# A change to a kernel

A Trainium2 kernel in raw Bass. Each change is traced through the code before it is run; then its result is given, and at the end why.

## The inputs

From the reference program:

~~~python
kernel_name = 'mk_flamingo_gated_d2_seqx_r4_350b77'
~~~

The reference program's inputs, by name, type and shape:

~~~text
x: float32 [8, 112, 256]
ctx_1024: float32 [8, 375, 256]
g_xattn: float32 [2]
g_ffn: float32 [2]
L0_xattn_gamma_x: float32 [256]
L0_xattn_beta_x: float32 [256]
L0_xattn_gamma_l: float32 [256]
L0_xattn_beta_l: float32 [256]
L0_xattn_Wq: float32 [256, 512]
L0_xattn_Wkv: float32 [256, 1024]
L0_xattn_Wo: float32 [512, 256]
L0_ffn_gate_w: float32 [256, 8]
L0_ffn_bias: float32 [8]
L0_ffn_up_w: float32 [8, 256, 1024]
L0_ffn_up_b: float32 [8, 1024]
L0_ffn_down_w: float32 [8, 1024, 256]
L0_ffn_down_b: float32 [8, 256]
L0_ffn_sw_up: float32 [256, 1024]
L0_ffn_sb_up: float32 [1024]
L0_ffn_sw_down: float32 [1024, 256]
L0_ffn_sb_down: float32 [256]
L1_xattn_Wq: float32 [256, 256]
L1_xattn_bq: float32 [256]
L1_xattn_Wk: float32 [256, 256]
L1_xattn_bk: float32 [256]
L1_xattn_Wv: float32 [256, 256]
L1_xattn_bv: float32 [256]
L1_xattn_Wo: float32 [256, 256]
L1_xattn_bo: float32 [256]
L1_ffn_sim_matrix: float32 [256, 16]
L1_ffn_gates: float32 [16]
L1_ffn_q_proj: float32 [16, 256, 64]
L1_ffn_k_proj: float32 [16, 256, 64]
L1_ffn_v_proj: float32 [16, 256, 64]
L1_ffn_o_proj: float32 [16, 64, 256]
~~~

## The kernel

This version passes the check below. Parts that the changes do not touch are left out, as marked.

~~~python
from contextlib import ExitStack
import numpy as np
import concourse.bass as bass
from concourse import mybir
F32 = mybir.dt.float32
F32R = mybir.dt.float32r
ALU = mybir.AluOpType
ACT = mybir.ActivationFunctionType
AX = mybir.AxisListType.X
P = 128
B, TQ, D = 8, 112, 256
TK = 375
TOK = B * TQ
KC = D // P
CR = TK // 3
# ... lines 16 to 23 left out
H1, DH1 = 16, 16
E1, DH2 = 16, 64
EPS = 1e-5
GA = 5
def positive(v):
    return not isinstance(v, int) or v > 0
def hold(eng, waits_seen):
    eng.sem_inc(waits_seen, 1)
def build(nc, a, out, xs, ys):
    ctx = ExitStack()
    with ctx:
# ... lines 35 to 38 left out
        ps = ctx.enter_context(nc.psum_tensor("ps", [P, 8, 512], F32))
# ... lines 40 to 43 left out
        headmask = sb("headmask", [P, 8])
# ... lines 45 to 50 left out
        xn = sb("xn", [TQ, B, D])
        xnT = sb("xnT", [P, KC, TOK])
# ... lines 53 to 60 left out
        negmax = sb("negmax", [P, 4])
# ... lines 62 to 74 left out
        before = sb("before", [TQ, TQ])
# ... lines 76 to 89 left out
        w1 = sb("w1", [P, 4, KC, D])
        b1 = sb("b1", [P, 2, KC])
# ... lines 92 to 129 left out
        (kT, vc, vm_0, vm_1, qt, qm_1, probs1, pT1,
         ) = layout(0, [P, B, KC, TK], [CR, B, 3, D], [CR, 3, H1, 32], [CR, 3, H1, 32], [P, KC, TQ],
                    [P, H1, TQ], [TQ, 4, TK], [CR, 8, 3 * TQ])
        qm_0 = OT[:, 2:4, :].rearrange("p c q -> p (c q)").rearrange("p (h q) -> p h q", h=H1)
        vm, qm = (vm_0, vm_1), (qm_0, qm_1)
        NEAR = 5
        near = wbuf0[:, 0:NEAR * KC * TK].rearrange("p (b c k) -> p b c k", b=NEAR, c=KC)
        (far,) = layout(19024, [P, B - NEAR, KC, TK])
# ... lines 138 to 164 left out
        s_xt, s_xte = sem("xn_transposed"), sem("xnT_ready")
# ... lines 166 to 169 left out
        def ring(tag):
            return {n: sem(f"{tag}_{n}") for n in (
                "t1", "q", "k", "v", "t1e", "qe", "ke", "ve", "s", "max", "exp", "rinv",
                "norm", "pt", "pte", "pv", "ote")}
        L0, L1 = ring("l0"), ring("l1")
        s_qt = sem("l1_q_biased")
# ... lines 176 to 178 left out
        s_res1, s_stat1, s_rstd1, s_sq1, s_glog, s_glogd = (sem("l1_rows_" + n) for n in (
# ... lines 180 to 204 left out
        (s_xb, s_m, s_mx, s_qkv, s_qk, s_qkTe, s_sc, s_scm, s_nm, s_ex, s_ri, s_p2, s_p2e, s_o, s_att, s_mixd, s_mt,
         s_mte) = (sem("f_" + n) for n in (
             "xb", "qkv_products", "mix_step", "qkv_ready", "qk_transposed", "qkT_ready", "scores", "masked", "max",
             "exp", "rinv", "p_transposed", "pT_ready", "o", "att", "mixed", "mix_transposed", "mixT_ready"))
# ... lines 209 to 212 left out
        def _(sp):
# ... lines 214 to 226 left out
            small = [
                (gate[:, :], a["gate"].rearrange("(a n) -> a n", a=1).broadcast_to([P, 4])),
                (headmask[:, :], a["headmask"]), (iota[:, :], a["iota"]), (causal[:, :], a["causal"]),
# ... lines 230 to 235 left out
                (b1[:, :, :].rearrange("p a c -> p (a c)"), a["bqk"]),
# ... lines 237 to 246 left out
            for k, name in enumerate(("w1q", "w1k", "w1v", "w1o")):
                sp.dma_start(w1[:, k], a[name].rearrange("(c p) n -> p c n", p=P)).then_inc(s_w1, 16)
# ... lines 249 to 301 left out
        def _(pool):
# ... lines 303 to 320 left out
            def ctx_norm(n, p, late=False):
# ... lines 322 to 327 left out
                if positive(n - 1):
# ... lines 329 to 334 left out
            def latents(n, p):
                if positive(n - 1):
                    pool.wait_ge(L0["v"], (n - 1) * 4)
                pool.tensor_copy(kvin[p][:, :, TK:NK0], xnT[:, :, bass.ds(n * TQ, TQ)]).then_inc(s_lat, 1)
# ... lines 339 to 341 left out
            pool.wait_ge(s_xte, B)
# ... lines 343 to 359 left out
            for k in range(2):
                for b in range(B):
                    pool.indirect_dma_start(
                        out=xs, out_offset=bass.IndirectOffsetOnAxis(ap=sloti[:, k * B + b:k * B + b + 1], axis=0),
                        in_=xn[:, b, :], in_offset=None).then_inc(s_scat, 16)
# ... lines 365 to 390 left out
            def spread(n):
# ... lines 392 to 394 left out
                if n >= 2:
                    pool.wait_ge(L1["pv"], (n - 1) * 4)
                src = vc[:, n].rearrange("p j (g o d) -> p j g o d", o=2, d=DH1)
                dst = vm[n % 2].rearrange("p j (g o) d -> p j g o d", o=2)
                bias = bv[0:CR, :].rearrange("p (g o d) -> p g o d", o=2, d=DH1)
                for j in range(3):
                    for o in (0, 1):
                        ins = pool.tensor_tensor(dst[:, j, :, o, 16 * o:16 * o + 16], src[:, j, :, o, :], bias[:, :, o, :],
# ... lines 403 to 408 left out
            def norms(taken, lo, hi):
                pool.wait_ge(s_glogd, taken)
                pool.tensor_tensor(rn2[:, lo:hi], n2[:, lo:hi], phalf[0:TQ, 0:hi - lo], ALU.pow).then_inc(s_gpow, 1)
            def q_heads(n):
                if n >= 2:
                    pool.wait_ge(L1["s"], (n - 1) * H1)
                for c in range(KC):
                    pool.wait_ge(s_qt, n * KC + c + 1)
                    pool.tensor_tensor(qm[n % 2][:, 8 * c:8 * c + 8, :],
                                       qt[:, c, :].unsqueeze(1).broadcast_to([P, 8, TQ]),
                                       headmask[:, :].unsqueeze(2).broadcast_to([P, 8, TQ]), ALU.mult).then_inc(L1["qe"], 1)
# ... lines 420 to 422 left out
            for n in range(1, B):
# ... lines 424 to 429 left out
                if n == 6:
                    norms(GA, 0, GA)
            def f_rows(n):
                pool.wait_ge(s_xte, 3 * B + n + 1)
                if n >= 2:
                    pool.wait_ge(s_m, (n - 1) * 8)
                pool.tensor_copy(xb[n % 2], xnT[:, :, n * TQ:(n + 1) * TQ]).then_inc(s_xb, 1)
# ... lines 437 to 439 left out
            norms(B, GA, B)
# ... lines 441 to 443 left out
        def _(act):
            def xnT_out(k, scale, bias):
                for t in range(B):
                    act.wait_ge(s_xt, k * B + t + 1)
                    for c in range(KC):
                        src = ps[:, t, c * TQ:(c + 1) * TQ]
                        dst = xnT[:, c, t * TQ:(t + 1) * TQ]
                        if scale is None:
                            ins = act.activation(dst, src, ACT.Copy)
                        else:
                            ins = act.activation(dst, src, ACT.Identity, scale=affine[:, scale, c:c + 1],
                                                 bias=affine[:, bias, c:c + 1])
                    ins.then_inc(s_xte, 1)
            act.wait_ge(s_const, 16 * N_CONST)
            def l0_t1(n, p):
                for c in range(KC):
                    act.wait_ge(L0["t1"], n * KC + c + 1)
                    if c == 0 and positive(n - 1):
                        act.wait_ge(L0["v"], (n - 1) * 4)
                    act.activation(kvin[p][:, c, 0:TK], ps[:, l0_bank("t1", n, c), 0:TK], ACT.Identity,
                                   scale=affine[:, 0, c:c + 1], bias=affine[:, 1, c:c + 1]).then_inc(L0["t1e"], 1)
            def l0_q(n, p):
                for k in range(2):
                    act.wait_ge(L0["q"], n * 2 + k + 1)
                    if k == 0 and positive(n - 1):
                        act.wait_ge(L0["s"], (n - 1) * H0)
                    bank = l0_bank("q", n, k)
                    act.activation(qaug[p][:, 4 * k:4 * k + 4, :].rearrange("p h q -> p (h q)"),
                                   ps[:, bank, 0:4 * TQ], ACT.Copy, scale=qsign[:, 0:1]).then_inc(L0["qe"], 1)
            def l0_v(n, p, j):
                act.wait_ge(L0["v"], n * 4 + j + 1)
                if j == 0 and positive(n - 1):
                    act.wait_ge(L0["pv"], (n - 1) * H0 // 2)
                act.activation(v0[p][:, j, :], ps[0:KP0, l0_bank("v", n, j), :], ACT.Copy).then_inc(L0["ve"], 1)
            def l0_exp(n, h):
                g = n * H0 + h
                act.wait_ge(L0["max"], g + 1)
                if positive(g - 3):
                    act.wait_ge(L0["pt"], g - 3)
                act.activation(probs[:, h % 4, 0:NK0], ps[0:TQ, h % 2, 0:NK0], ACT.Exp, bias=negmax[0:TQ, h % 2:h % 2 + 1],
                               accum_out=rsum[0:TQ, h % 4:h % 4 + 1]).then_inc(L0["exp"], 1)
# ... lines 485 to 495 left out
            def l0_x(n):
                act.wait_ge(s_xt, B + n + 1)
                act.activation(xnT[:, :, n * TQ:(n + 1) * TQ],
                               ps[:, l0_bank("x", n, 0), 0:KC * TQ].rearrange("p (c q) -> p c q", c=KC), ACT.Copy)\
                   .then_inc(s_xte, 1)
            def l0_r(n):
                act.wait_ge(s_rz, n + 1)
                act.activation(rt[:, 1, n * E0:(n + 1) * E0], rt[:, 0, n * E0:(n + 1) * E0], ACT.Exp, scale=-1.0)\
                   .then_inc(s_rexp, 1)
            def l0_batch(n, p, nxt):
                for h in range(H0):
# ... lines 507 to 511 left out
                    if n == 0 and h == 6:
                        act.wait_ge(s_small, 16 * N_SMALL)
                        act.activation(tgate[:, :], gate[:, :], ACT.Tanh).then_inc(s_tanh, 1)
                        act.activation(sgate[:, :], gates[:, :], ACT.Exp, scale=-1.0).then_inc(s_sge, 1)
                    if nxt:
# ... lines 517 to 535 left out
            def sh_gelu(u):
# ... lines 537 to 540 left out
                act.activation(hs[:, u % 4, :], ps[:, u % 2, 0:4 * TQ], ACT.Gelu, bias=upb[:, m:m + 1]).then_inc(s_gelu, 1)
# ... lines 542 to 558 left out
            for i in range(NTILE):
# ... lines 560 to 562 left out
                for m in range(FM):
                    if m % 4 == 0:
                        act.wait_ge(s_eup, 2 * i + m // 4 + 1)
                    act.activation(he[:, i % 2, m, :], ps[:, 2 * (i % 2) + m // 4, (m % 4) * SLOT:(m % 4 + 1) * SLOT],
                                   ACT.Gelu, bias=bt[:, i % 3, m:m + 1]).then_inc(s_egelu, 1)
            def kv_out(n):
                for k in range(KC):
                    act.wait_ge(s_kv, 4 * n + k + 1)
                    act.activation(kT[:, n, k, :], ps[:, k, 0:TK], ACT.Identity, bias=b1[:, 1, k:k + 1]).then_inc(s_kve, 1)
                act.wait_ge(s_kv, 4 * n + 3)
                act.activation(vc[:, n, 0:2, :].rearrange("p j d -> p (j d)"), ps[0:CR, 2, :], ACT.Copy).then_inc(s_kve, 1)
                act.wait_ge(s_kv, 4 * n + 4)
# ... lines 575 to 581 stand in the diff
                kv_out(n)
                for t in L1_ROWS[n]:
                    rowsT_out(t)
            def l1_exp(n, h):
                g = n * H1 + h
                act.wait_ge(L1["max"], g + 1)
                if positive(g - 3):
# ... lines 589 to 595 stand in the diff
                if g >= 8:
                    act.wait_ge(L1["pv"], g // 4 - 1)
                act.activation(pT1[:, g % 8, :], ps[0:CR, 2, 0:3 * TQ], ACT.Copy).then_inc(s_pta, 1)
            def l1_x(n):
                act.wait_ge(s_xt, 3 * B + n + 1)
                act.activation(xnT[:, :, n * TQ:(n + 1) * TQ], ps[:, 5, 0:KC * TQ].rearrange("p (c q) -> p c q", c=KC),
                               ACT.Copy).then_inc(s_xte, 1)
                act.wait_ge(s_xte, 3 * B + n + 1)
                act.activation(xsq[:, :, n * TQ:(n + 1) * TQ], xnT[:, :, n * TQ:(n + 1) * TQ], ACT.Square)\
                   .then_inc(s_sq1, 1)
            def gate_exp(k):
# ... lines 607 to 623 stand in the diff
                if step == 1:
                    act.wait_ge(s_qk, n + 1)
                    act.activation(qkT, ps[0:DH2, 4, 0:2 * TQ].rearrange("p (a q) -> p a q", a=2), ACT.Copy)\
                       .then_inc(s_qkTe, 1)
                if step == 2:
                    act.wait_ge(s_nm, n + 1)
                    act.activation(pr2, scm, ACT.Exp, bias=am[:, 0:1], accum_out=am[:, 1:2]).then_inc(s_ex, 1)
# ... lines 631 to 638 left out
            for n in range(B):
                for step in (1, 2, 4, 7):
                    f_att(n, step)
                    if n == 1 and step == 1:
                        gate_exp(1)
        @block.vector
        def _(dve):
# ... lines 646 to 650 left out
            def ctx_stats(n, p):
                dve.wait_ge(s_cx[p], (n // 2 + 1) * 16 if isinstance(n, int) else n * 8 + (8 if p else 16))
                if positive(n):
# ... lines 654 to 669 left out
            def tile_norm(k, src, last=True):
                dve.wait_ge(s_rstd, k + 1)
                dve.wait_ge(s_stat, k + 1)
                for t in range(B):
                    ins = dve.tensor_scalar(xn[:, t, :], src[:, t, :], mv[:, t, 0:1], rstd[:, t:t + 1],
# ... lines 675 to 679 left out
            def residual(k, g, bias):
                dve.wait_ge(s_tanh, 1)
                for t in range(B):
                    dve.wait_ge(s_op, k * B + t + 1)
                    src = ps[0:TQ, t, 0:D]
                    if bias is not None:
                        link(dve.tensor_tensor(xn[:, t, :], src, bias[0:TQ, :], ALU.add))
                        src = xn[:, t, :]
# ... lines 688 to 694 left out
            tile_stats(xn)
            tile_norm(1, xn)
            ctx_stats(1, 1)
            dve.wait_ge(s_const, 16 * N_CONST)
            def l0_k(n, p, m):
                dve.wait_ge(L0["k"], n * 4 + m + 1)
                if m == 0 and positive(n - 1):
# ... lines 702 to 705 left out
                    h = 2 * m + half
                    dve.tensor_tensor(kaug[p][0:64, h, 0:NK0], src, cos_t[64 * half:64 * half + 64, :], ALU.mult)
                    ins = dve.tensor_tensor(kaug[p][64:128, h, 0:NK0], src, sin_t[64 * half:64 * half + 64, :], ALU.mult)
                ins.then_inc(L0["ke"], 1)
            def softmax_max(L, g, h, n):
# ... lines 711 to 716 stand in the diff
                dve.reciprocal(rinv[0:TQ, r:r + 1], rsum[0:TQ, r:r + 1]).then_inc(L["rinv"], 1)
                dve.wait_ge(L["rinv"], g + 1)
                dve.tensor_scalar(buf[:, r, 0:n], buf[:, r, 0:n], rinv[0:TQ, r:r + 1], None, ALU.mult)\
                   .then_inc(L["norm"], 1)
            def l0_rows(n):
# ... lines 722 to 729 left out
            def l0_norm(n):
                dve.wait_ge(s_brstd, n + 1)
                dve.tensor_scalar(xn[:, n, :], x[:, n, :], mv[:, n, 0:1], rstd[:, n:n + 1], ALU.subtract, ALU.mult)\
# ... lines 733 to 739 left out
            def l0_batch(n, p, nxt, stats):
                for h in range(H0):
                    softmax_max(L0, n * H0 + h, h, NK0)
                    if n >= 2 and h == 4:
                        l0_logits(n - 2)
                    if nxt and h >= 4:
                        l0_k(n + 1, 1 - p, h - 4)
                    if h >= 1 or positive(n):
# ... lines 748 to 764 left out
            def bc(v, n):
                return v.unsqueeze(2).broadcast_to([v.shape[0], v.shape[1], n])
            def bcm(v, m):
                return v.unsqueeze(1).broadcast_to([v.shape[0], m, v.shape[1]])
# ... lines 769 to 773 left out
            def first_largest(view, m, oh, work, iota_v, top, val, idx):
                link(dve.tensor_reduce(top, view, AX, ALU.max))
                link(dve.tensor_tensor(work, view, bc(top, m), ALU.is_lt))
                link(dve.tensor_scalar(work, work, 1000.0, None, ALU.mult))
                link(dve.tensor_tensor(work, work, iota_v, ALU.add))
                link(dve.tensor_reduce(idx, work, AX, ALU.min))
                link(dve.tensor_tensor(oh, work, bc(idx, m), ALU.is_equal))
            io8 = bcm(iota[0:TQ, 0:E0], B)
# ... lines 782 to 792 left out
            dve.tensor_tensor(wtok[:, :, 0:E0], rv(10), bc(rs1[:, 5, :], E0), ALU.mult).then_inc(s_route, 1)
# ... lines 794 to 796 left out
            link(dve.tensor_tensor(cmp7[:, :, 0:7], bc(cnt, 7), bcm(edges[:, :], E0), ALU.is_gt))
            link(dve.tensor_reduce(ex[:, 0, :], cmp7[:, :, 0:7], AX, ALU.add))
            link(dve.tensor_tensor(cmp7[:, :, :], bcm(ex[:, 0, :], E0), lower[:, :].rearrange("p (a b) -> p a b", a=E0),
                                   ALU.mult))
            link(dve.tensor_reduce(ex[:, 1, :], cmp7[:, :, :], AX, ALU.add))
            link(dve.scalar_tensor_tensor(ex[:, 2, :], ex[:, 0, :], float(SLOT), ex[:, 1, :], ALU.mult, ALU.add))
            sv = slots[:, :].rearrange("p (t e) -> p t e", t=B)
            link(dve.tensor_tensor(sv, rk[:, 0:B * E0].rearrange("p (t e) -> p t e", t=B), bcm(ex[:, 1, :], B), ALU.add))
            link(dve.tensor_tensor(rt[:, 5, :], rt[:, 4, :], slots[:, :], ALU.mult))
            link(dve.tensor_tensor(rt[:, 8, :], rt[:, 7, :], slots[:, :], ALU.mult))
            link(dve.tensor_reduce(slotf[:, 0:B], rv(5), AX, ALU.add))
            link(dve.tensor_reduce(slotf[:, B:], rv(8), AX, ALU.add))
            dve.tensor_copy(sloti[:, :], slotf[:, :]).then_inc(s_idx, 1)
            link(dve.tensor_tensor(own[:, :, :], bcm(ex[0:1, 2, :], NTILE), bc(firsts[:, :], E0), ALU.is_le))
            link(dve.tensor_reduce(ownf[:, 0:NTILE], own[:, :, :], AX, ALU.add))
# ... lines 812 to 854 left out
            def rows_norm(t):
                dve.wait_ge(s_mrstd, t // 2 + 1)
                dve.tensor_scalar(xn[:, t, :], x[:, t, :], mv[:, t, 0:1], rstd[:, t:t + 1], ALU.subtract, ALU.mult)\
                   .then_inc(s_xn, 1)
            for b in range(B):
# ... lines 860 to 863 left out
                link(dve.tensor_reduce(rs1[:, 0, b:b + 1], acc[:, b, :], AX, ALU.max, apply_absolute_value=True))
# ... lines 865 to 872 left out
                if b % 2:
                    ins.then_inc(s_mstat, 1)
                if b >= 3 and b % 2:
                    rows_norm(b - 3)
                    rows_norm(b - 2)
# ... lines 878 to 894 stand in the diff
                    dve.wait_ge(L1["pv"], g // 4 - 1)
                dve.tensor_copy(pT1[:, g % 8, :], ps[0:CR, 3, 0:3 * TQ]).then_inc(s_ptv, 1)
            def l1_rows(n):
                dve.wait_ge(s_op, B + n + 1)
                link(dve.tensor_tensor(xn[:, n, :], ps[0:TQ, 5, 0:D], bo[0:TQ, :], ALU.add))
                dve.scalar_tensor_tensor(x[:, n, :], xn[:, n, :], tgate[0:TQ, 1:2], x[:, n, :], ALU.mult, ALU.add)\
                   .then_inc(s_res1, 1)
                dve.wait_ge(s_res1, n + 1)
                link(dve.bn_stats(st6[:, n, :], x[:, n, :]))
                dve.bn_aggr(mv[:, n, :], st6[:, n, :]).then_inc(s_stat1, 1)
            def l1_norm(n):
                dve.wait_ge(s_rstd1, n + 1)
                dve.tensor_scalar(xn[:, n, :], x[:, n, :], mv[:, n, 0:1], rstd[:, n:n + 1], ALU.subtract, ALU.mult)\
                   .then_inc(s_xn, 1)
            def l1_logits(n):
                dve.wait_ge(s_glog, n + 1)
                if n == 0:
                    dve.tensor_copy(n2[:, B:], ps[0:TQ, 5, 32:32 + E1])
                dve.tensor_copy(n2[:, n:n + 1], ps[0:TQ, 5, E1:E1 + 1])
                dve.tensor_copy(g1[:, 0, n * E1:(n + 1) * E1], ps[0:TQ, 5, 0:E1]).then_inc(s_glogd, 1)
            def gate_const():
                dve.wait_ge(s_sge, 1)
                dve.wait_ge(s_gpow, 1)
                dve.tensor_scalar(sgate[:, :], sgate[:, :], 1.0, None, ALU.add)
                link(dve.tensor_scalar(n2[:, B:], rn2[:, B:], 1e-12, None, ALU.max))
                dve.reciprocal(gates[:, :], sgate[:, :])
                link(dve.reciprocal(rn2[:, B:], n2[:, B:]))
            def gate_part(part, lo, hi):
                m = hi - lo
                def gr(k):
                    return g1[:, k, lo * E1:hi * E1]
                def gv(k):
                    return gr(k).rearrange("p (b e) -> p b e", b=m)
                io16 = bcm(iota[0:TQ, :], m)
                if part == 0:
                    dve.wait_ge(s_gpow, 2 if lo == 0 else 3)
                    link(dve.tensor_scalar(n2[:, lo:hi], rn2[:, lo:hi], 1e-12, None, ALU.max))
                    link(dve.reciprocal(rn2[:, lo:hi], n2[:, lo:hi]))
                    link(dve.tensor_tensor(gv(0), gv(0), bc(rn2[:, lo:hi], E1), ALU.mult))
                    link(dve.tensor_tensor(gv(0), gv(0), bcm(rn2[:, B:], m), ALU.mult))
                    link(dve.tensor_tensor(gv(0), gv(0), bcm(gates[0:TQ, :], m), ALU.subtract))
                if part == 1:
                    first_largest(gv(0), E1, gv(4), gv(5), io16, gs[:, 0, lo:hi], None, gs[:, 1, lo:hi])
                if part == 2:
                    link(dve.scalar_tensor_tensor(gr(6), gr(4), -8.0, gr(0), ALU.mult, ALU.add))
                    first_largest(gv(6), E1, gv(7), gv(8), io16, gs[:, 2, lo:hi], None, gs[:, 3, lo:hi])
                if part == 3:
                    link(dve.tensor_tensor(gr(9), gr(4), gr(7), ALU.add))
                    link(dve.tensor_scalar(gs[:, 4, lo:hi], gs[:, 0, lo:hi], 0.0, None, ALU.is_le))
                    link(dve.tensor_tensor(gv(9), gv(9), bc(gs[:, 4, lo:hi], E1), ALU.mult))
                    link(dve.tensor_scalar(gr(10), gr(0), 0.0, None, ALU.is_gt))
                    link(dve.tensor_tensor(gr(9), gr(9), gr(10), ALU.add))
                    link(dve.tensor_scalar(gr(11), gr(0), 0.0, None, ALU.max))
                    link(dve.tensor_scalar(gs[:, 5, lo:hi], gs[:, 0, lo:hi], 0.0, None, ALU.max))
                    dve.tensor_tensor(gv(1), gv(11), bc(gs[:, 5, lo:hi], E1), ALU.subtract).then_inc(s_gz, 1)
                if part == 4:
                    dve.wait_ge(s_gexp, 1 if lo == 0 else 2)
                    link(dve.tensor_tensor(gr(3), gr(2), gr(9), ALU.mult))
                    link(dve.tensor_reduce(gs[:, 1, lo:hi], gv(3), AX, ALU.add))
                    link(dve.reciprocal(gs[:, 2, lo:hi], gs[:, 1, lo:hi]))
                    link(dve.tensor_tensor(rw[:, lo:hi, :], gv(3), bc(gs[:, 2, lo:hi], E1), ALU.mult))
            def l1_sums(n):
                dve.wait_ge(L1["exp"], (n + 1) * H1)
                if n:
                    dve.wait_ge(s_rT, n)
                dve.reciprocal(rinv1[:, :], rsum1[:, n % 2, :]).then_inc(s_rall, 1)
                dve.wait_ge(s_rall, n + 1)
                dve.tensor_copy(rwide[:, :, :], bc(rinv1[:, :], DH1)).then_inc(s_rw1, 1)
            def l1_ot(n):
                dve.wait_ge(L1["pv"], (n + 1) * 4)
                dve.wait_ge(s_rT, n + 1)
                dve.tensor_copy(rinvT[:, :], ps[:, 4, KC * TQ:2 * KC * TQ]).then_inc(s_rTe, 1)
# ... lines 967 to 996 stand in the diff
            def rwe(n, e):
                return rw[:, n, e:e + 1]
            def f_mix(n, p, g):
                dve.wait_ge(s_m, n * 8 + g + 1)
                if g:
                    dve.wait_ge(s_mx, n * 8 + g)
                for o, m in ((0, mix0), (1, mix1)):
                    src = ps[0:TQ, g % 4, o * 192:o * 192 + 192]
                    if g == 0:
                        if o == 0:
                            if positive(n):
# ... lines 1008 to 1015 left out
            def f_att(n, p, step):
                if step == 2:
# ... lines 1018 to 1021 left out
                    dve.tensor_reduce(am[:, 0:1], scm, AX, ALU.max, negate=True).then_inc(s_nm, 1)
# ... lines 1023 to 1025 left out
                if step == 5:
# ... lines 1027 to 1030 left out
                    dve.tensor_tensor(mixed, bcm(att, E1),
                                      bc(rw[:, n, :], DH2), ALU.mult)\
# ... lines 1033 to 1037 left out
            l1_logits(6)
            f_mix(0, 0, 0)
            l1_rows(7)
            for g in range(1, 4):
                f_mix(0, 0, g)
            l1_norm(7)
            for g in range(4, 8):
                f_mix(0, 0, g)
            for n in range(1, B):
                for g in range(8):
                    f_mix(n, n % 2, g)
                    if n == 1 and g == 0:
                        l1_logits(7)
                    f_att(n - 1, (n - 1) % 2, g)
                    if n == 1 and g in (3, 5, 7):
                        gate_part((g - 3) // 2, GA, B)
                    if n == 2 and g in (1, 3):
                        gate_part(3 + g // 2, GA, B)
            for g in range(8):
                f_att(7, 1, g)
                if g in (2, 3, 5):
                    f_out((2, 3, 5).index(g))
# ... lines 1060 to 1062 left out
        def _(pe):
            def T(dst, src, k):
                return pe.transpose(dst, src, ident[0:k, 0:k])
            def xn_T(k, j):
                for t in range(B):
                    pe.wait_ge(s_xn, j * B + t + 1)
                    for c in range(KC):
                        ins = T(ps[:, t, c * TQ:(c + 1) * TQ], xn[:, t, c * P:(c + 1) * P], TQ)
                    ins.then_inc(s_xt, 1)
            pe.wait_ge(s_const, 16 * N_CONST)
            def l0_t1(n, p):
                pe.wait_ge(s_hat, n + 1)
                for c in range(KC):
                    bank = l0_bank_free("t1", n, c)
                    for t in range(3):
                        ins = T(ps[:, bank, t * CR:(t + 1) * CR], hat[p][:, t, c * P:(c + 1) * P], CR)
                    ins.then_inc(L0["t1"], 1)
            def l0_bank_free(kind, n, j):
                i = L0_SEQ.index((kind, n, j))
                if i >= 3:
# ... lines 1083 to 1085 left out
                    elif was == "x":
                        pe.wait_ge(s_xte, B + m + 1)
                    elif was == "r":
# ... lines 1089 to 1092 left out
            def l0_q(n, p):
                pe.wait_ge(s_lat, n + 1)
                for k in range(2):
                    bank = l0_bank_free("q", n, k)
                    for h in range(4):
                        for c in range(KC):
                            ins = pe.matmul(ps[:, bank, h * TQ:(h + 1) * TQ], wq[:, c, 4 * k + h, :],
                                            kvin[p][:, c, TK:NK0], start=(c == 0), stop=(c == KC - 1))
# ... lines 1101 to 1119 left out
            def l0_x(n):
                pe.wait_ge(s_xn, B + n + 1)
                bank = l0_bank_free("x", n, 0)
                for c in range(KC):
                    ins = T(ps[:, bank, c * TQ:(c + 1) * TQ], xn[:, n, c * P:(c + 1) * P], TQ)
                ins.then_inc(s_xt, 1)
            def l0_r(n):
                if n == 0:
                    pe.wait_ge(s_small, 16 * N_SMALL)
                pe.wait_ge(s_xte, B + n + 1)
                bank = l0_bank_free("r", n, 0)
                for c in range(KC):
                    ins = pe.matmul(ps[0:TQ, bank, 0:E0], xnT[:, c, n * TQ:(n + 1) * TQ], gw[:, c, :],
                                    start=(c == 0), stop=(c == KC - 1))
                ins.then_inc(s_rlog, 1)
            def l0_s(n, p, h):
                g = n * H0 + h
                if h == 0:
                    pe.wait_ge(L0["qe"], (n + 1) * 2)
                    pe.wait_ge(L0["ke"], (n + 1) * 4)
                if positive(g - 1):
                    pe.wait_ge(L0["exp"], g - 1)
                pe.matmul(ps[0:TQ, h % 2, 0:NK0], qaug[p][:, h, :], kaug[p][:, h, 0:NK0], start=True, stop=True)\
                  .then_inc(L0["s"], 1)
            def l0_pt(g, h):
                pe.wait_ge(L0["norm"], g + 1)
                if positive(g - 1):
                    pe.wait_ge(L0["pte"], g - 1)
                for j in range(4):
                    ins = T(ps[0:KP0, 2 + h % 2, j * TQ:(j + 1) * TQ], probs[:, h % 4, j * KP0:(j + 1) * KP0], TQ)
                ins.then_inc(L0["pt"], 1)
            def l0_pv(n, h):
# ... lines 1152 to 1157 left out
                for j in range(4):
                    for k in (0, 1):
                        ins = pe.matmul(ps[64 * k:64 * k + 64, 4, (h // 2) * TQ:(h // 2 + 1) * TQ],
                                        v0[p][:, j, (h + k) * DH0:(h + k + 1) * DH0],
                                        pT[:, (g + k) % 4, j * TQ:(j + 1) * TQ], start=(j == 0), stop=(j == 3),
                                        tile_position=(0, 64 * k))
                ins.then_inc(L0["pv"], 1)
            def l0_batch(n, p, nxt):
                for h in range(H0):
# ... lines 1167 to 1169 left out
                    if nxt:
# ... lines 1171 to 1176 left out
                    if nxt and h >= 4:
# ... lines 1178 to 1182 left out
                    if h % 2 == 0:
                        if h >= 4:
                            l0_pv(n, h - 4)
                        elif n:
# ... lines 1187 to 1190 left out
            pe.wait_ge(s_xte, B)
# ... lines 1192 to 1197 left out
            def sh_up(u):
# ... lines 1199 to 1201 left out
                for c in range(KC):
                    ins = pe.matmul(ps[:, u % 2, 0:4 * TQ], sw_u[:, c, m * P:(m + 1) * P],
                                    xnT[:, c, half * 4 * TQ:(half + 1) * 4 * TQ], start=(c == 0), stop=(c == KC - 1))
                ins.then_inc(s_up, 1)
            def sh_down(u):
# ... lines 1207 to 1210 left out
                for t in range(4):
                    dst = ps[0:TQ, 2 + 2 * half + t // 2, (t % 2) * D:(t % 2) * D + D]
                    ins = pe.matmul(dst, hs[:, u % 4, t * TQ:(t + 1) * TQ], sw_d[:, m, :],
                                    start=(m == 0 and t % 2 == 0), stop=False, skip_group_check=True)
                    if m == FM - 1:
                        g = 4 * half + t
                        ins = pe.matmul(dst, wT[:, g * TQ:(g + 1) * TQ], dnb[:, :], start=False, stop=True,
                                        skip_group_check=True)
                ins.then_inc(s_down, 1)
            def ranks():
                pe.wait_ge(s_mask, 1)
                pe.matmul(ps[0:TQ, 6, 0:B * E0], before[:, :], rt[:, 9, :], start=True, stop=False, skip_group_check=True)
                for b in range(B):
                    m = rt[:, 9, b * E0:(b + 1) * E0].unsqueeze(1).broadcast_to([TQ, B - b, E0])
                    ins = pe.matmul(ps[0:TQ, 6, (b + 1) * E0:(B + 1) * E0].rearrange("p (t e) -> p t e", e=E0),
                                    ones[0:TQ, 0:TQ], m, start=False, stop=(b == B - 1), skip_group_check=True)
                ins.then_inc(s_rank, 1)
            def w_T(half):
# ... lines 1229 to 1231 left out
                for t in range(4):
                    ins = T(ps[0:E0 + 1, 7, t * TQ:(t + 1) * TQ], wtok[:, 4 * half + t, :], TQ)
# ... lines 1234 to 1239 left out
            pe.wait_ge(L0["exp"], B * H0)
# ... lines 1241 to 1262 left out
            def e_rows(i):
# ... lines 1264 to 1266 left out
                for c in range(KC):
                    ins = T(ps[:, 6 + i % 2, c * SLOT:(c + 1) * SLOT], xg[:, i % 3, c * P:(c + 1) * P], SLOT)
                ins.then_inc(s_xgt, 1)
            def e_up(i):
                pe.wait_ge(s_wu[i % 3], 16 * (i // 3 + 1))
                pe.wait_ge(s_xgte, i + 1)
                for m in range(FM):
                    if m % 4 == 0 and i >= 2:
                        pe.wait_ge(s_egelu, (i - 2) * FM + m + 4)
                    for c in range(KC):
                        ins = pe.matmul(ps[:, 2 * (i % 2) + m // 4, (m % 4) * SLOT:(m % 4 + 1) * SLOT],
                                        wu[i % 3][:, c, m * P:(m + 1) * P], xgT[:, i % 2, c, :],
                                        start=(c == 0 and m % 4 == 0), stop=(c == KC - 1), skip_group_check=True)
# ... lines 1280 to 1305 left out
            def kv(n):
# ... lines 1307 to 1311 left out
                for k in range(KC):
                    if n:
                        pe.wait_ge(s_kve, 4 * n - 3 + k)
                    for c in range(KC):
                        ins = pe.matmul(ps[:, k, 0:TK], w1[:, 1, c, k * P:(k + 1) * P], src[:, c, :],
                                        start=(c == 0), stop=(c == KC - 1))
                    ins.then_inc(s_kv, 1)
                for j in range(3):
                    if n and j != 1:
                        pe.wait_ge(s_kve, 4 * n - 1 + j // 2)
                    for c in range(KC):
                        ins = pe.matmul(ps[0:CR, 2 + j // 2, (j % 2) * D:(j % 2) * D + D], src[:, c, j * CR:(j + 1) * CR],
                                        w1[:, 2, c, :], start=(c == 0 and j != 1), stop=(c == KC - 1),
                                        skip_group_check=True)
                    if j:
                        ins.then_inc(s_kv, 1)
# ... lines 1328 to 1345 stand in the diff
                kv(n)
                for t in L1_ROWS[n]:
                    rows_T(t)
                if n == B - 2:
# ... lines 1350 to 1363 stand in the diff
                    pe.wait_ge((s_pta, s_ptv)[g % 2], g // 2)
                for j in range(3):
                    ins = T(ps[0:CR, 2 + h % 2, j * TQ:(j + 1) * TQ], probs1[:, h % 4, j * CR:(j + 1) * CR], TQ)
                ins.then_inc(L1["pt"], 1)
            def l1_pv(n, k):
                pe.wait_ge(s_pta, n * 8 + 2 * k + 2)
                pe.wait_ge(s_ptv, n * 8 + 2 * k + 2)
                if k == 0:
                    pe.wait_ge(s_vm, n + 1)
                    if n:
                        pe.wait_ge(L1["ote"], n)
                col = (k // 2) * TQ
# ... lines 1376 to 1387 stand in the diff
                    ins = pe.matmul(ps[0:TQ, 5, 0:D], OT[:, c, n * TQ:(n + 1) * TQ], w1[:, 3, c, :], start=(c == 0),
                                    stop=(c == KC - 1))
                ins.then_inc(s_op, 1)
            def l1_x(n):
                pe.wait_ge(s_xn, 3 * B + n + 1)
                pe.wait_ge(s_res1, n + 1)
                for c in range(KC):
                    ins = T(ps[:, 5, c * TQ:(c + 1) * TQ], xn[:, n, c * P:(c + 1) * P], TQ)
                ins.then_inc(s_xt, 1)
            def l1_g(n):
                pe.wait_ge(s_sq1, n + 1)
                if n == 0:
                    pe.wait_ge(s_gsq, 1)
                    for c in range(KC):
                        pe.matmul(ps[0:TQ, 5, 32:32 + E1], ones[:, 0:TQ], simsq[:, c, :], start=(c == 0), stop=(c == KC - 1))
                for c in range(KC):
                    pe.matmul(ps[0:TQ, 5, 0:E1], xnT[:, c, n * TQ:(n + 1) * TQ], simm[:, c, :], start=(c == 0),
                              stop=(c == KC - 1))
                for c in range(KC):
                    ins = pe.matmul(ps[0:TQ, 5, E1:E1 + 1], xsq[:, c, n * TQ:(n + 1) * TQ], ones[:, 0:1], start=(c == 0),
                                    stop=(c == KC - 1))
                ins.then_inc(s_glog, 1)
            def l1_rT(n):
                pe.wait_ge(s_rw1, n + 1)
                for c in range(KC):
# ... lines 1413 to 1439 stand in the diff
            l1_rT(7)
            l1_g(6)
            pe.wait_ge(s_pta, 8 * B)
            pe.wait_ge(s_ptv, 8 * B)
            pe.wait_ge(L1["exp"], B * H1)
            pe.wait_ge(s_wF, 32)
            def f_qkv(n, p, g):
                if g == 0:
                    pe.wait_ge(s_xb, n + 1)
                if positive(n * 8 + g - 3):
# ... lines 1450 to 1455 left out
            def f_att(n, p, step):
                if step == 1:
                    pe.wait_ge(s_qkv, n + 1)
                    if positive(n):
                        pe.wait_ge(s_mte, n)
                    hold(pe, s_seen)
                    T(ps[0:DH2, 4, 0:TQ], qkv[:, p, 0:64], TQ)
                    T(ps[0:DH2, 4, TQ:2 * TQ], qkv[:, p, 64:128], TQ).then_inc(s_qk, 1)
# ... lines 1464 to 1466 left out
                if step == 4:
                    pe.wait_ge(s_ex, n + 1)
                    T(ps[0:TQ, 6, 0:TQ], pr2, TQ).then_inc(s_p2, 1)
# ... lines 1470 to 1472 left out
                if step == 7:
                    pe.wait_ge(s_mixd, n + 1)
                    for k in range(8):
                        ins = T(ps[:, 4 + k // 4, (k % 4) * TQ:(k % 4 + 1) * TQ],
# ... lines 1477 to 1488 left out
            for g in range(8):
                f_qkv(0, 0, g)
                if g == 1:
                    l1_o(7)
                if g == 4:
                    l1_x(7)
            for n in range(1, B):
                for g in range(8):
                    f_qkv(n, n % 2, g)
                    if n == 1 and g == 0:
                        l1_g(7)
                        pe.wait_ge(s_glogd, B)
                        pe.wait_ge(L1["ote"], B)
                    f_att(n - 1, (n - 1) % 2, g)
            for g in range(8):
                f_att(7, 1, g)
                if g in (1, 2, 4, 5):
                    f_out((1, 2, 4, 5).index(g))
            for t in range(4, B):
# ... lines 1508 to 1514 stand in the diff
        seq.extend(("t1", n, c) for c in range(2))
        seq.extend(("q", n, k) for k in range(2))
        for j in range(4):
            if j == 0 and into >= 2:
# ... lines 1519 to 1522 left out
    rows(0, -1)
    for n in range(B):
        if n >= 2:
            seq.append(("x", n - 2, 0))
        if n + 1 < B:
            rows(n + 1, n)
# ... lines 1529 to 1532 left out
def l0_bank(kind, n, j):
    return 5 + L0_SEQ.index((kind, n, j)) % 3
def constants():
# ... lines 1536 to 1544 left out
    c["headmask"] = (np.arange(P)[:, None] // DH1 == np.arange(8)[None, :]).astype(np.float32)
# ... lines 1546 to 1552 left out
def kernel(**inputs):
# ... lines 1554 to 1556 left out
    def chunks(v):
        return v.reshape(KC, P).T
    wq = i["L0_xattn_Wq"].reshape(D, H0, DH0)
    arrays = {
# ... lines 1561 to 1566 left out
        "upb": np.concatenate([i["L0_ffn_sb_up"], i["L0_ffn_up_b"].reshape(-1)]).reshape((E0 + 1) * FM, P).T,
        "sw_down": i["L0_ffn_sw_down"], "sb_down": i["L0_ffn_sb_down"],
        "w1q": i["L1_xattn_Wq"].T, "w1k": i["L1_xattn_Wk"].T, "w1v": i["L1_xattn_Wv"].T, "w1o": i["L1_xattn_Wo"].T,
# ... lines 1570 to 1585 left out
~~~

## The check

Each version is built for the chip and then run in the instruction-level simulator with its race detector on. The run must end, and the outputs must be finite and agree with the reference within bounds. A version can fail by a data race, a semaphore race, a deadlock, NaN or inf, wrong values, a read of memory that it has not written, or a refusal by the build. The simulator fills memory that was never written with NaN and refuses most reads of bytes that still belong to an earlier tile.

## Change 1, to the kernel above

~~~diff
--- before.py
+++ after.py
@@ -575,7 +575,7 @@
                 act.activation(vc[:, n, 2, :], ps[0:CR, 3, 0:D], ACT.Copy).then_inc(s_kve, 1)
             def rowsT_out(t):
                 act.wait_ge(s_xt, 2 * B + t + 1)
-                act.activation(xnT[:, :, t * TQ:(t + 1) * TQ], ps[:, 4 + t % 2, 0:KC * TQ].rearrange("p (c q) -> p c q", c=KC),
+                act.activation(xnT[:, :, t * TQ:(t + 1) * TQ], ps[:, 4 + t % 2 * (t < B - 1), 0:KC * TQ].rearrange("p (c q) -> p c q", c=KC),
                                ACT.Copy).then_inc(s_xte, 1)
             act.activation(simsq[:, :, :], simm[:, :, :], ACT.Square).then_inc(s_gsq, 1)
             for n in range(B):
@@ -589,7 +589,7 @@
                     act.wait_ge(L1["pt"], g - 3)
                 if h == 0 and n >= 2:
                     act.wait_ge(s_rall, n - 1)
-                act.activation(probs1[:, h % 4, :], ps[0:TQ, h % 2, 0:TK], ACT.Exp, bias=negmax[0:TQ, h % 2:h % 2 + 1],
+                act.activation(probs1[:, h % 4, :], ps[0:TQ, S_BANKS[h % 4], 0:TK], ACT.Exp, bias=negmax[0:TQ, h % 4:h % 4 + 1],
                                accum_out=rsum1[:, n % 2, HEADS[h]:HEADS[h] + 1]).then_inc(L1["exp"], 1)
             def l1_pt(g):
                 act.wait_ge(L1["pt"], g + 1)
@@ -607,17 +607,18 @@
                 lo, hi = (0, GA * E1) if k == 0 else (GA * E1, B * E1)
                 act.wait_ge(s_gz, k + 1)
                 act.activation(g1[:, 2, lo:hi], g1[:, 1, lo:hi], ACT.Exp).then_inc(s_gexp, 1)
-            def l1_batch(n):
-                for h in range(H1):
-                    l1_exp(n, h)
-                    if h % 2 == 0 and (h >= 2 or n):
-                        l1_pt(n * H1 + h - 2)
-                    if n == 7 and h == 12:
-                        gate_exp(0)
-                    if n and h == 14:
-                        l1_x(n - 1)
+            def l1_step(n, u):
+                l1_exp(n, 2 * u)
+                if n or u:
+                    l1_pt(n * H1 + 2 * u - 2)
+                l1_exp(n, 2 * u + 1)
+                if n == 7 and u == 6:
+                    gate_exp(0)
+                if n and u == 7:
+                    l1_x(n - 1)
             for n in range(B):
-                l1_batch(n)
+                for u in range(H1 // 2):
+                    l1_step(n, u)
             l1_pt(8 * H1 - 2)
             l1_x(7)
             def f_att(n, step):
@@ -711,6 +712,10 @@
                 dve.wait_ge(L["s"], g + 1)
                 dve.tensor_reduce(negmax[0:TQ, h % 2:h % 2 + 1], ps[0:TQ, h % 2, 0:n], AX, ALU.max, negate=True)\
                    .then_inc(L["max"], 1)
+            def l1_max(n, h):
+                dve.wait_ge(L1["s"], n * H1 + h + 1)
+                dve.tensor_reduce(negmax[0:TQ, h % 4:h % 4 + 1], ps[0:TQ, S_BANKS[h % 4], 0:TK], AX, ALU.max, negate=True)\
+                   .then_inc(L1["max"], 1)
             def softmax_norm(L, g, h, buf, n):
                 dve.wait_ge(L["exp"], g + 1)
                 r = h % 4
@@ -878,17 +883,20 @@
             rows_norm(6)
             rows_norm(7)
             def l1_q(n, p):
+                dve.wait_ge(L1["q"], (n + 1) * KC)
+                if positive(n):
+                    dve.wait_ge(L1["qe"], n * KC)
                 for c in range(KC):
-                    dve.wait_ge(L1["q"], n * KC + c + 1)
-                    if positive(n):
-                        dve.wait_ge(L1["qe"], n * KC)
-                    dve.tensor_scalar(qt[:, c, :], ps[:, 6 + c, 0:TQ], b1[:, 0, c:c + 1], 0.25,
+                    dve.tensor_scalar(qt[:, c, :], ps[:, 5, (2 + c) * P:(2 + c) * P + TQ], b1[:, 0, c:c + 1], 0.25,
                                       ALU.add, ALU.mult).then_inc(s_qt, 1)
                 if n == 0:
+                    dve.wait_ge(s_qt, KC)
                     for c in range(KC):
-                        dve.wait_ge(s_qt, c + 1)
-                        dve.tensor_tensor(qm[p][:, 8 * c:8 * c + 8, :], bcm(qt[:, c, :], 8), bc(headmask[:, :], TQ),
-                                          ALU.mult).then_inc(L1["qe"], 1)
+                        for r in (0, 1):
+                            rows = slice(64 * r, 64 * r + 64)
+                            ins = dve.tensor_tensor(qm[p][rows, 8 * c + 4 * r:8 * c + 4 * r + 4, :], bcm(qt[rows, c, :], 4),
+                                                    bc(headmask[rows, 4 * r:4 * r + 4], TQ), ALU.mult)
+                        ins.then_inc(L1["qe"], 1)
             def l1_pt(g):
                 dve.wait_ge(L1["pt"], g + 1)
                 if g >= 8:
@@ -967,30 +975,32 @@
                 dve.wait_ge(s_rTe, n + 1)
                 dve.tensor_tensor(OT[:, 0:KC, n * TQ:(n + 1) * TQ], ps[:, 4, 0:KC * TQ].rearrange("p (c q) -> p c q", c=KC),
                                   rinvT[:, :].rearrange("p (c q) -> p c q", c=KC), ALU.mult).then_inc(L1["ote"], 1)
-            def l1_batch(n, p, nxt):
-                for h in range(H1):
-                    softmax_max(L1, n * H1 + h, h, TK)
-                    if nxt and h == 6:
-                        l1_q(n + 1, 1 - p)
-                    if h % 2 and (h >= 3 or n):
-                        l1_pt(n * H1 + h - 2)
-                    if n and h == 1:
-                        l1_sums(n - 1)
-                    if n and h == 4:
-                        l1_ot(n - 1)
-                    if n >= 2 and h == 2:
-                        l1_logits(n - 2)
-                    if n == 4 and h == 3:
-                        gate_const()
-                    if n == 7 and h in (3, 5, 7, 11, 14):
-                        gate_part((3, 5, 7, 11, 14).index(h), 0, GA)
-                    if n and h == 9:
-                        l1_rows(n - 1)
-                    if n and h == 12:
-                        l1_norm(n - 1)
+            def l1_step(n, u, p, nxt):
+                l1_max(n, 2 * u)
+                l1_max(n, 2 * u + 1)
+                if n or u >= 2:
+                    l1_pt(n * H1 + 2 * u - 3)
+                if n and u == 1:
+                    l1_sums(n - 1)
+                if n >= 2 and u == 2:
+                    l1_logits(n - 2)
+                if n and u == 3:
+                    l1_ot(n - 1)
+                if nxt and u == 4:
+                    l1_q(n + 1, 1 - p)
+                if n and u == 5:
+                    l1_rows(n - 1)
+                if n and u == 6:
+                    l1_norm(n - 1)
+                if n == 4 and u == 1:
+                    gate_const()
+                if n == 7 and u in (1, 2, 4, 5, 7):
+                    gate_part((1, 2, 4, 5, 7).index(u), 0, GA)
             l1_q(0, 0)
             for n in range(B):
-                l1_batch(n, n % 2, n + 1 < B)
+                for u in range(H1 // 2):
+                    l1_step(n, u, n % 2, n + 1 < B)
+            l1_pt(8 * H1 - 3)
             l1_sums(7)
             l1_pt(8 * H1 - 1)
             l1_ot(7)
@@ -1328,18 +1338,21 @@
             def rows_T(t):
                 pe.wait_ge(s_xn, 2 * B + t + 1)
                 if t >= 2:
-                    pe.wait_ge(s_xte, 2 * B + t - 1)
+                    pe.wait_ge(s_xte, 2 * B + (t - 1 if t < B - 1 else t))
                 for c in range(KC):
-                    ins = T(ps[:, 4 + t % 2, c * TQ:(c + 1) * TQ], xn[:, t, c * P:(c + 1) * P], TQ)
+                    ins = T(ps[:, 4 + t % 2 * (t < B - 1), c * TQ:(c + 1) * TQ], xn[:, t, c * P:(c + 1) * P], TQ)
                 ins.then_inc(s_xt, 1)
             def l1_q(n):
-                pe.wait_ge(s_xte, 2 * B + n + 1)
+                pe.wait_ge(s_xte, 2 * B + n + 1 if n else 2 * B + 6)
+                if n >= 2:
+                    pe.wait_ge(s_glogd, n - 1)
+                if n:
+                    pe.wait_ge(s_qt, n * KC)
                 for k in range(KC):
-                    if n:
-                        pe.wait_ge(s_qt, (n - 1) * KC + k + 1)
                     for c in range(KC):
-                        ins = pe.matmul(ps[:, 6 + k, 0:TQ], w1[:, 0, c, k * P:(k + 1) * P],
-                                        xnT[:, c, n * TQ:(n + 1) * TQ], start=(c == 0), stop=(c == KC - 1))
+                        ins = pe.matmul(ps[:, 5, (2 + k) * P:(2 + k) * P + TQ], w1[:, 0, c, k * P:(k + 1) * P],
+                                        xnT[:, c, n * TQ:(n + 1) * TQ], start=(c == 0 and k == 0), stop=(c == KC - 1),
+                                        skip_group_check=True)
                     ins.then_inc(L1["q"], 1)
             pe.wait_ge(s_w1, 64)
             for n in range(B):
@@ -1350,14 +1363,17 @@
                     l1_q(0)
             pe.wait_ge(s_kve, 4 * B)
             pe.wait_ge(s_xte, 3 * B)
-            def l1_s(n, p, h):
-                g = n * H1 + h
-                if h == 0:
+            def l1_s(n, p, u):
+                g = n * H1 + 2 * u
+                if u == 0:
                     pe.wait_ge(L1["qe"], (n + 1) * KC)
-                if positive(g - 1):
-                    pe.wait_ge(L1["exp"], g - 1)
-                pe.matmul(ps[0:TQ, h % 2, 0:TK], qm[p][:, HEADS[h], :], kT[:, n, HEADS[h] // 8, :], start=True, stop=True)\
-                  .then_inc(L1["s"], 1)
+                if g >= 4:
+                    pe.wait_ge(L1["exp"], g - 2)
+                for r in (0, 1):
+                    h = HEADS[2 * u + r]
+                    pe.matmul(ps[0:TQ, S_BANKS[(2 * u + r) % 4], 0:TK], qm[p][64 * r:64 * r + 64, h, :],
+                              kT[64 * r:64 * r + 64, n, h // 8, :], start=True, stop=True,
+                              tile_position=(64 * r, 0)).then_inc(L1["s"], 1)
             def l1_pt(g, h):
                 pe.wait_ge(L1["exp"], g + 1)
                 if g >= 2:
@@ -1376,12 +1392,15 @@
                 for j in range(3):
                     for i in range(4):
                         g = n * H1 + 4 * k + i
-                        ins = pe.matmul(ps[32 * i:32 * i + 32, 4, col:col + TQ], vm[n % 2][:, j, HEADS[4 * k + i], :],
+                        h = HEADS[4 * k + i]
+                        q = 32 * (h % 8 // 2)
+                        ins = pe.matmul(ps[q:q + 32, 4, col:col + TQ], vm[n % 2][:, j, h, :],
                                         pT1[:, g % 8, j * TQ:(j + 1) * TQ], start=(j == 0 and k % 2 == 0),
-                                        stop=(j == 2 and k % 2 == 1), tile_position=(0, 32 * i))
+                                        stop=(j == 2 and k % 2 == 1), tile_position=(0, q))
                 ins.then_inc(L1["pv"], 1)
             def l1_o(n):
                 pe.wait_ge(L1["ote"], n + 1)
+                pe.wait_ge(s_qt, min(n + 3, B) * KC)
                 if n:
                     pe.wait_ge(s_glogd, n)
                 for c in range(KC):
@@ -1413,27 +1432,33 @@
                     ins = T(ps[:, 4, (KC + c) * TQ:(KC + c + 1) * TQ],
                             rwide[:, 8 * c:8 * c + 8, :].rearrange("p h d -> p (h d)"), TQ)
                 ins.then_inc(s_rT, 1)
-            def l1_batch(n, p, nxt):
-                for h in range(H1):
-                    l1_s(n, p, h)
-                    if n >= 2 and h == 1:
-                        l1_g(n - 2)
-                    if nxt and h == 4:
-                        l1_q(n + 1)
-                    if n and h == 7:
-                        l1_o(n - 1)
-                    if n and h == 14:
-                        l1_x(n - 1)
-                    if h >= 2 or n:
-                        l1_pt(n * H1 + h - 2, (h - 2) % 16)
-                    if h % 4 == 2:
-                        if h >= 6:
-                            l1_pv(n, (h - 6) // 4)
-                        elif n:
-                            l1_pv(n - 1, 3)
-                            l1_rT(n - 1)
+            def l1_step(n, u, p, nxt):
+                g = n * H1 + 2 * u
+                l1_s(n, p, u)
+                if u % 2 == 0:
+                    if u >= 4:
+                        l1_pv(n, u // 2 - 2)
+                    elif n:
+                        l1_pv(n - 1, u // 2 + 2)
+                if n and u == 2:
+                    l1_rT(n - 1)
+                if n >= 2 and u == 1:
+                    l1_g(n - 2)
+                if n or u >= 2:
+                    l1_pt(g - 3, (g - 3) % H1)
+                if n or u:
+                    l1_pt(g - 2, (g - 2) % H1)
+                if nxt and u == 3:
+                    l1_q(n + 1)
+                if n and u == 5:
+                    l1_o(n - 1)
+                if n and u == 7:
+                    l1_x(n - 1)
             for n in range(B):
-                l1_batch(n, n % 2, n + 1 < B)
+                for u in range(H1 // 2):
+                    l1_step(n, u, n % 2, n + 1 < B)
+            l1_pv(7, 2)
+            l1_pt(8 * H1 - 3, 13)
             l1_pt(8 * H1 - 2, 14)
             l1_pt(8 * H1 - 1, 15)
             l1_pv(7, 3)
@@ -1508,7 +1533,8 @@
                 f_out(t)
 N_CONST, N_W0, N_SMALL, N_FILL = 5, 3, 18, 8
 L1_ROWS = ((), (), (0,), (1, 2), (3, 4), (5, 6), (7,), ())
-HEADS = [8 * c + 2 * i + o for c in range(2) for o in range(2) for i in range(4)]
+HEADS = [8 * c + 2 * i + o for c in range(2) for o in range(2) for i in (0, 2, 1, 3)]
+S_BANKS = (0, 1, 6, 7)
 def l0_sequence():
     seq = []
     def rows(n, into):
~~~

### Trace

1. Hunks in order.
 - ACT `rowsT_out`: bank `4 + t % 2 * (t < B - 1)`, so t=7 uses bank 4.
 - ACT `l1_exp`: reads `ps[..., S_BANKS[h % 4]]` (banks 0, 1, 6, 7) and `negmax` column h%4.
 - ACT `l1_step`: exp, pt, exp per pair.
 - DVE `l1_max`: same banks, `negmax` has 4 columns.
 - DVE `l1_q`: reads bank 5, columns 256:368 and 384:496; n==0 masks by 64-partition halves.
 - DVE `l1_step`: reordered batch.
 - PE `rows_T`, `l1_q` (bank 5, one group start), `l1_s` (K=64 row tiles, two banks), `l1_pv` (column tile q), `l1_o` (new wait), `l1_step`.
 - `HEADS` permuted, `S_BANKS` added.

2. `HEADS` with i in (0,2,1,3): c=0,o=0 gives 0,4,2,6; o=1 gives 1,5,3,7; c=1 adds 8. Pair u=0 is heads 0 and 4: head 0 occupies partitions 0-15 and head 4 partitions 64-79. Pair (2,6): 32 and 96. Pair (1,5): 16 and 80. So r=0 lies in rows 0-63 and r=1 in 64-127. With K=64 halves the masked rest of each half is zero.

3. Does n==0 masking leave unread rows unwritten? Writes are rows 64r, heads 8c+4r..+4; heads 0-3 for r=0, 4-7 for r=1. Reads use rows 0-63 for heads 0-3 and 64-127 for 4-7. They match. `headmask[rows, 4r:4r+4]` broadcasts [64,4,TQ], shapes agree, and both SBUF inputs start on the same quadrant. `qm_1` is written in full by Pool. Two instructions precede one increment; the DVE is in order, as the former increments assumed. `dve.wait_ge(s_qt, KC)` covers qt.

4. `l1_pv`: q = 32*(h%8//2): heads 0,4,2,6 give 0,64,32,96; heads 1,5,3,7 the same. `vm` puts odd heads at columns 16-31, so o=0 and o=1 accumulate into the same quadrant: k even starts at j==0, k odd stops. Each quadrant gets one start per column block. OT row 32*(h%8//2)+16*o = 16*(h%8), the natural head order; formerly 32*i with i = h%8//2, the same. `rsum1` uses HEADS[h], natural order; consistent. `start` for k=2 clears the bank bits of k=0's columns, which are finished by then.

5. Score ring. `l1_s` at g>=4 waits exp >= g-2, so pair g-4,g-3 has been exponentiated (g-3+1 = g-2). Max is implied by exp. `negmax` column h%4: `l1_max(g)` rewrites what exp g-4 read; s g follows that exp, for both members of the pair. `probs1[:, h%4]`: exp g waits pt >= g-3, so transpose g-4 is finished. Across the batch, 16%4=0, so columns continue.

6. First use of banks 6,7 in L1: g=2, with no wait as g<4. Previously l1_q used 6 and 7; now it uses 5. Other users before are earlier phases whose waits the printed `pe.wait_ge(s_xte, 3*B)` and `s_kve` sit after; e-phase use of 6,7 was formerly guarded before l1_q. The last printed expert user of 6,7 is `e_rows`, read by xgT evacuation; `e_up` waits `s_xgte, i+1`, on PE, for all i. Closed.

7. `l1_q(0)` runs at n==B-2=6 after `rows_T(7)`. It writes bank 5, which rows_T for t=1,3,5 used. L1_ROWS[5]=(5,6), [6]=(7,). Wait `s_xte >= 2B+6` means t=5 evacuated; bank 5 is free since 7 moved to bank 4. rows_T(7) waits `2B+7`, t=6 evacuated from bank 4. Other t wait 2B+t-1, unchanged. xnT of n=0 is ready. Bank 5's shift is met by the DVE read for n=0 through L1["q"].

8. Bank 5 sharing: l1_q(n+1) at u=3 of batch n, read by DVE at u=4. Other bank-5 users: l1_g(n-2) at u=1, l1_o(n-1) at u=5, l1_x(n-1) at u=7. l1_q(n') waits `s_glogd >= n'-1`, n'=n+1: n, but logits up to n-2 give count n-1 at most by then. Numbers: batch n=1: l1_q(2) waits glogd >= 1.
 l1_g(0) is issued at n=2, u=1. So l1_q(2) in batch 1, u=3, waits for a logit whose matmul comes in batch 2? The call is `l1_q(n + 1)` and inside `if n >= 2: pe.wait_ge(s_glogd, n - 1)` with n=2: wait 1. s_glogd increments in DVE `l1_logits(n-2)` at n>=2. PE issues in order, so the wait at batch 1 u=3 precedes l1_g(0) on the same queue.

9. Check whether another increment of s_glogd exists. Printed: `l1_logits` ends `.then_inc(s_glogd, 1)`; `l1_logits(n - 2)` runs only for n >= 2, waiting `s_glog >= n-1`, from `l1_g`.  Its only other printed users are waits: `norms` on Pool, `l1_o` and the tail on PE. No other printed line raises it.

10. The chain, by hand. Batch 0: `l1_q(1)` has n=1, skips the s_glogd wait, and waits s_qt >= 2, met by DVE's `l1_q(0,0)`. Batch 1, u=0: `l1_s`, `l1_pv(0,2)`, transposes. u=1: no `l1_g` (needs n>=2). u=2: `l1_pv(0,3)`, `l1_rT(0)`. u=3: `l1_q(2)` waits `s_xte >= 2B+3` (met), then `s_glogd >= 1`. The value is 0. It becomes 1 only after `l1_g(0)`, called in batch 2 at u=1, later in the same PE stream; and that needs `s_sq1` from `l1_x(0)`, which PE issues in batch 1 at u=7, also later. PE cannot pass its own wait, so the engine stands still; ACT and DVE then wait for scores of batch 1, u=4. Step 8's bound holds: at u=3 of batch n at most n-1 logits exist, while n are demanded.

11. Is the order rescued by `L1["ote"]` or by a bank-5 need? No: before `l1_q(2)` the last bank-5 access is DVE's read of l1_q(1), which `s_qt >= 4` covers; the s_glogd wait is not satisfiable whatever its purpose.

12. Remaining places, briefly. `l1_o(n)` waits `s_qt >= min(n+3,B)*KC`: for n=0 in batch 1, 6, the q of n=2 issued at u=3; consistent by itself. DVE `l1_pt(g-3)` odd and ACT `l1_pt(g-2)` even match PE's transposes. PE `l1_pv` in batch 0 at u=4 is k=0, needing pta>=2 and ptv>=2, that is transposes 0 to 3; PE has issued 4 and 3 by u=3. DVE handles 3 at u=3. Met.

13. Forecast: batch 0 runs through with ordered banks and written operands; in batch 1 the PE queue halts at `pe.wait_ge(s_glogd, n - 1)` in `l1_q(2)`, on every schedule. The run is expected to hang there, ahead of any output comparison.

Verdict before the run: it deadlocks (chance of passing: 3 in 100).

### Result

The version deadlocked.

~~~text
DeadlockException: Deadlock detected!
simulate(): machine quiescent with 11 timeline(s) still parked — deadlock:
  Core 0: DVE waits for PE, PE waits for DVE.
  The program has branches, so an instruction said to be still to come may never run.
  Core 0: DVE is stuck at I-4585 (TensorReduce, kernel.py:717): l1_s (Sem150) is 24 and must be >= 25. PE I-8476 (Matmult, kernel.py:1374) would add 1, but comes 5 instructions after I-8470, where PE is stuck; 103 more instructions would add to it.
  Core 0: PE is stuck at I-8470 (EventSemaphore, just before kernel.py:1353): l1_rows_gating_taken (Sem171) is 0 and must be >= 1. DVE I-4655 (TensorCopy, kernel.py:922) would add 1, but comes 41 instructions after I-4585, where DVE is stuck; 7 more instructions would add to it.
  Core 0: ACT is stuck at I-2418 (EventSemaphore, just before kernel.py:592): l1_max (Sem151) is 24 and must be >= 25. DVE I-4585 (TensorReduce, kernel.py:717) would add 1, but DVE is stuck at it; 103 more instructions would add to it.
  Core 0: PL is stuck at I-1206 (
~~~

## Trying a fix

Step 10 of the trace found this. PE's I-8470 is the wait of `l1_q(2)`: `l1_rows_gating_taken` is 0 and needs 1. DVE's 24 against 25 is its follow-on in batch 1, u=4. The count asked is one too high.

~~~diff
--- before.py
+++ after.py
@@ -1345,6 +1345,6 @@
             def l1_q(n):
                 pe.wait_ge(s_xte, 2 * B + n + 1 if n else 2 * B + 6)
-                if n >= 2:
-                    pe.wait_ge(s_glogd, n - 1)
+                if n >= 3:
+                    pe.wait_ge(s_glogd, n - 2)
                 if n:
                     pe.wait_ge(s_qt, n * KC)
~~~

`l1_q(n)` runs in batch n-1, after `l1_g(n - 3)`, whose logits DVE takes as count n-2. That count is reachable and still guards bank 5; for n=2, `s_qt >= 4` covers the last reader. `l1_o` already asks for an issued count. The transposes, the first `l1_pv` and `l1_o`'s `s_qt` wait were traced without a cycle. The risk is a second fault hidden after batch 1, in left-out Pool lines or in the final phase. Chance of passing: 86 in 100.

The patched version passed the check.

The patched version passed the check, which confirms that the count was one too high and that no second fault stopped a later batch; it was not run on a chip. The patch cures the fault. From `l1_q(3)` on, the wait still orders the new query product after the last gating logits read from bank 5. It gives up no part of the change, and `l1_o` needs no mending.

## Why change 1 failed

An engine's queue cannot pass its own wait, so a count may only ask for increments that need nothing standing behind the wait in that queue. Here each increment of `s_glogd` needs an `l1_g` of PE's own queue. `l1_q(n)` runs in batch n-1 at `u == 3`, and the last gating product issued by then is `l1_g(n - 3)`, so n-2 is both the reachable count and the one that bank 5 needs.

Before the change the query products used banks 6 and 7 and had no `s_glogd` wait. A chip would hang too: in the printed code only `l1_logits` raises `s_glogd`, and its first call needs `l1_g(0)`, which stands behind the wait. The Trainium skill's page "Debugging Trainium Hangs" names unsatisfiable semaphore waits as a cause.

The trace in hindsight. Steps 8 and 10 decided it, with the right semaphore, batch and count, and step 10's halt before the scores of batch 1, u=4 is where the run stopped. Step 12's count stands: in batch 0, transpose 0 comes at u=1, u=2 issues 1 and 2, and u=3 issues 3 and 4. Step 6 rested on partly left-out expert-phase lines; the patched version passed the check with the same banks. That pass also bears out, for the checker, what steps 2 and 4 say of the paired row tiles and the `HEADS` order.

To carry over. When a change gives an instruction in an engine's queue a new wait, count, from the first trip where the wait applies, how many of the increments it asks for can come without any instruction that stands behind the wait in that queue, whichever engine makes them.
